# A change to a kernel

A Trainium2 kernel in raw Bass. Each change is traced through the code before it is run; then its result is given, and at the end why.

## The inputs

From the reference program:

~~~python
kernel_name = 'mk_prb_d1_jaxref_r8_14e9fd'
_drawn_inputs = setup_inputs
def setup_inputs(seed: int=0):
    np.random.seed(seed)
    _w = jnp.asarray
    def _L0_attn_setup():
        import jax, jax.numpy as jnp
        import numpy as np
        B, T = (4, 256)
        D_MODEL = 128
        N_HEADS = 8
        HEAD_DIM = 32
        KV_LRANK = 64
        def _orthogonalize_per_head(w):
            chunks = w.reshape(N_HEADS, HEAD_DIM, D_MODEL)
            def ns(m):
                A = m @ m.T
                Bm = 1.5 * jnp.eye(HEAD_DIM, dtype=m.dtype) - 0.5 * A
                return Bm @ m
            return jax.vmap(ns)(chunks).reshape(w.shape)
        key = jax.random.key(seed)
        ks = jax.random.split(key, 6)
        def lin(k, out_dim, in_dim):
            bound = 1.0 / np.sqrt(in_dim)
            return jax.random.uniform(k, (out_dim, in_dim), jnp.float32, -bound, bound)
        Wq = _orthogonalize_per_head(lin(ks[0], N_HEADS * HEAD_DIM, D_MODEL))
        return {'x': jax.random.normal(ks[1], (B, T, D_MODEL), jnp.float32), 'Wq': Wq, 'Wkv_down': lin(ks[2], KV_LRANK, D_MODEL), 'Wk_up': lin(ks[3], N_HEADS * HEAD_DIM, KV_LRANK), 'Wv_up': lin(ks[4], N_HEADS * HEAD_DIM, KV_LRANK), 'Wo': lin(ks[5], D_MODEL, N_HEADS * HEAD_DIM)}
    _L0_attn_in = _L0_attn_setup()
    def _L0_ffn_setup():
        import jax, jax.numpy as jnp
        import numpy as np
        TOP_K = 2
        key = jax.random.key(seed)
        ks = jax.random.split(key, 5)
        B, T, D, F, E = (2, 256, 128, 512, 8)
        x = jax.random.normal(ks[0], (B, T, D), dtype=jnp.float32)
        router_w = jax.random.normal(ks[1], (D, E + 1), dtype=jnp.float32) * 0.02
        router_b = jax.random.normal(ks[2], (E + 1,), dtype=jnp.float32) * 0.02
        w1 = jax.random.normal(ks[3], (E, D, F), dtype=jnp.float32) * 0.02
        w2 = jax.random.normal(ks[4], (E, F, D), dtype=jnp.float32) * 0.02
        return {'x': x, 'router_w': router_w, 'router_b': router_b, 'w1': w1, 'w2': w2}
    _L0_ffn_in = _L0_ffn_setup()
    _d = {'L0_attn_x': _L0_attn_in['x'], 'L0_attn_Wq': _L0_attn_in['Wq'], 'L0_attn_Wkv_down': _L0_attn_in['Wkv_down'], 'L0_attn_Wk_up': _L0_attn_in['Wk_up'], 'L0_attn_Wv_up': _L0_attn_in['Wv_up'], 'L0_attn_Wo': _L0_attn_in['Wo'], 'L0_ffn_router_w': _L0_ffn_in['router_w'], 'L0_ffn_router_b': _L0_ffn_in['router_b'], 'L0_ffn_w1': _L0_ffn_in['w1'], 'L0_ffn_w2': _L0_ffn_in['w2']}
    _x0 = _d['L0_attn_x']
    _d['L0_attn_x'] = jax.random.normal(jax.random.fold_in(jax.random.key(seed), 1), (4, 1024, 128), dtype=_x0.dtype)
    del _x0
    return _d
def setup_inputs(seed=0):
    import zlib
    import numpy as np
    out = dict(_drawn_inputs(seed))
    spreads = {}
    factors = {'L0_attn_Wq': 7.567,
     'L0_attn_Wkv_down': 7.632,
     'L0_attn_Wk_up': 7.562,
     'L0_attn_Wv_up': 6.046,
     'L0_attn_Wo': 6.062,
     'L0_ffn_router_b': 36.296,
     'L0_ffn_w1': 45.68,
     'L0_ffn_w2': 41.517,
     'L0_ffn_router_w': 8.0}
    for name, (base, spread) in spreads.items():
        noise = np.random.default_rng([zlib.crc32(name.encode()), seed]).standard_normal(out[name].shape)
        drawn = base * np.exp(spread * noise) if base else spread * noise
        out[name] = jnp.asarray(drawn.astype(out[name].dtype))
    for name, factor in factors.items():
        out[name] = (out[name] * factor).astype(out[name].dtype)
    return out
~~~

## The kernel

This version passes the check below. Parts that the changes do not touch are left out, as marked.

~~~python
import concourse.bass as bass
from concourse import mybir
from contextlib import ExitStack
B, T, D = 4, 1024, 128
H, HD, R = 8, 32, 64
E, F = 8, 512
N = B * T
W = 512
CH = N // W
TILES = N // 128
G = 4
KC = T // 128
FC = F // 128
E1 = E + 1
EPS = 1e-5
SCALE = HD ** -0.5
fp32 = mybir.dt.float32
f32r = mybir.dt.float32r
ALU = mybir.AluOpType
ACT = mybir.ActivationFunctionType
AX = mybir.AxisListType
MAXES = [("max", u) for u in range(G * 4 * 2)] + [("turn", 0)]
def projections(latent):
    lat = [("latent", j) for j in range(2)] if latent else []
    return lat + [(k, j) for j in range(2) for k in ("q", "k")] + [("v", j) for j in range(2)]
def cut(units, sizes):
    out, at = [], 0
    for s in sizes:
        out.append(units[at:at + s])
        at += s
    assert at == len(units)
    return out
def group_steps(g, last):
    nxt = [] if last and g == 1 else projections(latent=(g == 1))
    maxes = cut(MAXES, [5, 0, 4, 6, 6, 6, 6, 0])
    maxes[1], maxes[2] = nxt[:-2], nxt[-2:] + maxes[2]
    return maxes + ([[]] * 8 if last and g == 1 else cut(MAXES, [5, 5, 5, 5, 5, 5, 3, 0]))
def between(units):
    return [units[len(units) * j // 5:len(units) * (j + 1) // 5] for j in range(5)]
PROLOGUE = projections(latent=True) + MAXES
BATCH = [u for g in range(2) for s in group_steps(g, False) for u in s]
AUX_BATCH = len(BATCH)
assert AUX_BATCH % 2 == 0
TURNS = [n for n, u in enumerate(BATCH) if u[0] == "turn"]
LAST_SPLIT = [PROLOGUE.index(("q", 1))] + [n for n, u in enumerate(BATCH) if u == ("q", 1)]
def build(nc, xn_d, xT_d, wqT_d, wdT_d, wkT_d, wvT_d, woT_d, rw_d, rb_d, w1_d, w2_d, out_d):
    gates_d = nc.dram_tensor("gates_d", (E1 * TILES, 128), fp32, kind="Internal").ap()
    ctx = ExitStack()
    with ctx:
        def sb(name, shape, dt=fp32, at=ctx):
            return at.enter_context(nc.sbuf_tensor(name, shape, dt))
        def sem(name):
            return ctx.enter_context(nc.semaphore(name))
        ident = sb("ident", [128, 128])
        ones = sb("ones", [128, HD])
        xhi = sb("xhi", [D, N], f32r)
        xlo = sb("xlo", [D, N], f32r)
        acc = sb("acc", [D, N])
# ... lines 59 to 66 left out
        wo = sb("wo", [128, 2, D])
# ... lines 68 to 88 left out
        w1_hi = sb("w1_hi", [D, 2, F], f32r, at=early)
        w1_lo = sb("w1_lo", [D, 2, F], f32r, at=early)
# ... lines 91 to 98 left out
        qst = [sb(f"qst{i}", [3 * HD + 1, 2, G, W], f32r) for i in range(2)]
        kst = [sb(f"kst{i}", [3 * HD + 1, G, T], f32r) for i in range(2)]
# ... lines 101 to 106 left out
        P = [sb(f"P{i}", [128, G, W]) for i in range(4)]
# ... lines 108 to 112 left out
        rden = sb("rden", [128, W])
        on = sb("on", [128, W])
        ps = [ctx.enter_context(nc.psum_tensor(f"ps{i}", [128, 2, W], fp32)) for i in range(2)]
        aux = [ctx.enter_context(nc.psum_tensor(f"aux{i}", [128, W], fp32)) for i in range(2)]
        ps_o = ctx.enter_context(nc.psum_tensor("ps_o", [128, W], fp32))
        ps_d = ctx.enter_context(nc.psum_tensor("ps_d", [128, W], fp32))
        x_in = [sem(f"x_in{i}") for i in range(4)]
# ... lines 120 to 129 left out
        xlo_set = sem("xlo_set")
# ... lines 131 to 133 left out
        rec_done = sem("rec_done")
# ... lines 135 to 137 left out
        gates_turned = sem("gates_turned")
        gatesT_set = sem("gatesT_set")
# ... lines 140 to 145 left out
        gelu_done = sem("gelu_done")
        hlo_done = sem("hlo_done")
        down_done = sem("down_done")
        yg_done = sem("yg_done")
# ... lines 150 to 152 left out
        aux_ready = sem("aux_ready")
        aux_free = [sem(f"aux_free{i}") for i in range(2)]
# ... lines 155 to 158 left out
        st_ready = sem("st_ready")
        exp_done = sem("exp_done")
        pv_done = sem("pv_done")
        psum_done = sem("psum_done")
        den_done = sem("den_done")
        o_copied = sem("o_copied")
        on_done = sem("on_done")
        wo_done = sem("wo_done")
        attn_added = sem("attn_added")
        out_done = sem("out_done")
        PAIRS = E // 2
        ITEMS = 2 * CH
        STACK = 16 * 6 * G
        CONSTS = 16 * 10
        def split3(out, w_hi, w_lo, m_hi, m_lo, start, stop):
            nc.tensor.matmul(out, w_hi, m_lo, start=start, stop=False)
            nc.tensor.matmul(out, w_lo, m_hi, start=False, stop=False)
            return nc.tensor.matmul(out, w_hi, m_hi, start=False, stop=stop)
        def sections(eng, batch):
            batch(0, True, False)
            with eng.Fori(1, B - 1) as b:
                batch(b, False, False)
            batch(B - 1, False, True)
        def aux_at(b, local):
            return len(PROLOGUE) + AUX_BATCH * b + local
        def aux_bank(local):
            return (len(PROLOGUE) + local) % 2
        def aux_turn(b, local):
            return (AUX_BATCH // 2) * b + (len(PROLOGUE) + local) // 2
        def wait_unit_read(eng, b, local):
            eng.wait_ge(aux_free[aux_bank(local)], aux_turn(b, local) + 1)
        block = ctx.enter_context(nc.Block())
        @block.sync
        def _(sp):
# ... lines 193 to 213 left out
            def load_weights(e):
                sp.wait_ge(w_split, e)
                sp.dma_start(w1_f[:, :], w1_d[bass.ds(e, 1)].rearrange("e d f -> d (e f)")).then_inc(w_in, 16)
                sp.dma_start(w2_f[:, :, :],
                             w2_d[bass.ds(e, 1)].rearrange("e (c p) d -> p (e c) d", p=128)).then_inc(w_in, 16)
            def pair(p, last):
                for j in range(2):
                    if not (last and j == 1):
                        load_weights(2 * p + j + 1)
                if not last:
                    for j in range(2):
                        sp.wait_ge(yg_done, 2 + ITEMS * p + CH * (j + 1))
                        sp.dma_start(gbc[:, j, :], rows[bass.ds(2 * p + j + 2, 1)].rearrange("e n -> (e n)")
                                     .partition_broadcast(128)).then_inc(gbc_in[j], 16)
# ... lines 228 to 230 left out
            def stack(b, unit, n, par, old):
                for k in range(2):
                    wait_unit_read(sp, b, unit + k)
                if old:
                    sp.wait_ge(st_ready, 32 * n - 32)
                for h in range(G):
                    rows = slice(HD * h, HD * (h + 1))
                    for r, src in enumerate((k_hi, k_lo, k_hi)):
                        sp.dma_start(kst[par][HD * r:HD * (r + 1), h, :].bitcast(fp32),
                                     src[rows, :].bitcast(fp32)).then_inc(stacked[par], 16)
                    for r, src in enumerate((q_hi, q_hi, q_lo)):
                        sp.dma_start(qst[par][HD * r:HD * (r + 1), :, h, :].bitcast(fp32),
                                     src[rows, :].rearrange("p (a w) -> p a w", a=2)
                                     .bitcast(fp32)).then_inc(stacked[par], 16)
            def max_row(b, unit, k):
                wait_unit_read(sp, b, unit)
                par, half = (k % 4) // 2, k % 2
                sp.dma_start(qst[par][3 * HD:3 * HD + 1, half, :, :].rearrange("p h w -> p (h w)").bitcast(fp32),
                             maxT[:, k % 2, :].bitcast(fp32)).then_inc(max_in[k % 2], 16)
            def store(b):
                for half in range(2):
                    sp.wait_ge(attn_added, 4 * b + 3 + half)
                    at = T * b + W * half
                    sp.dma_start(out_d[:, bass.ds(at, W)], acc[:, bass.ds(at, W)]).then_inc(out_done, 16)
            sp.wait_ge(stack_ones, 2)
            stack(0, LAST_SPLIT[0] - len(PROLOGUE), 0, 0, False)
            max_row(0, -1, 0)
            def batch(b, first, last):
                stack(b, LAST_SPLIT[1], 2 * b + 1, 1, not first)
                max_row(b, TURNS[0], 1)
                max_row(b, TURNS[1], 2)
                if not first:
                    store(b - 1)
                if not last:
                    stack(b, LAST_SPLIT[2], 2 * b + 2, 0, True)
                max_row(b, TURNS[2] - (8 if last else 0), 3)
                if not last:
                    max_row(b, TURNS[3], 4)
            sections(sp, batch)
            store(B - 1)
            sp.wait_ge(out_done, 16 * CH)
        @block.gpsimd
        def _(pool):
# ... lines 274 to 282 left out
            def add_gated(m, i):
                pool.wait_ge(yg_done, 3 + m)
                cols = slice(W * i, W * (i + 1))
                nc.gpsimd.tensor_tensor(acc[:, cols], acc[:, cols], yg[:, i % 2, :], ALU.add).then_inc(yg_added, 1)
# ... lines 287 to 312 left out
            def pair_sum(i, k, j):
                J = 4 * i + j
                pool.wait_ge(exp_done, 16 * i + 4 * j + 4)
                if not (k == "first" and j == 0):
                    pool.wait_ge(den_done, J)
                a, c = P[(2 * j) % 4], P[(2 * j + 1) % 4]
                nc.gpsimd.tensor_tensor(Psum[:, :, :], a[:, :, :], c[:, :, :], ALU.add).then_inc(psum_done, 1)
            def batch(b, first, last):
                for k in range(4):
                    for j in range(4):
                        pair_sum(4 * b + k, "first" if first and k == 0 else k, j)
            sections(pool, batch)
        @block.scalar
        def _(act):
# ... lines 327 to 339 left out
            nc.scalar.copy(gatesT[:, :, :],
                           ps_d[0:3 * TILES, 0:384].rearrange("r (a t) -> r a t", a=3)).then_inc(gatesT_set, 1)
            def gelu(p, k):
                m = ITEMS * p + k
                for c in range(FC):
                    u = FC * m + c
                    act.wait_ge(up_done, u + 1)
                    if c == 0:
                        act.wait_ge(down_done, m + 1)
                    act.wait_ge(hlo_done, u + 1)
                    src = ps[c // 2][:, c % 2, :]
                    nc.scalar.activation(h_hi[:, k % 2, c, :], src, ACT.Gelu)
                    nc.scalar.activation(hf[:, c % 2, :], src, ACT.Gelu).then_inc(gelu_done, 1)
# ... lines 353 to 355 left out
            def exps(b, first, last):
                local, proj = 0, 0
                for g in range(2):
                    n = 2 * b + g
                    for s, units in enumerate(group_steps(g, last)):
                        i, c = 2 * n + s // 8, s % 8
                        for hp in range(2):
                            u = 16 * i + 2 * c + hp
                            act.wait_ge(st_ready, u + 1)
                            if not (first and g == 0 and s < 4):
                                act.wait_ge(pv_done, 8 * i + c - 3)
                                act.wait_ge(psum_done, 4 * i + c // 2 - 1)
                            nc.scalar.activation(P[c % 4][:, 2 * hp:2 * hp + 2, :], ps[hp][:, :, :], ACT.Exp,
                                                 scale=SCALE).then_inc(exp_done, 1)
                        if c == 0 and not (first and g == 0 and s == 0):
                            copy_o(i - 1, first and g == 0 and s == 8)
                        for kind, j in units:
                            project(b, g + 1, kind, j, aux_at(b, local), aux_bank(local))
                            local += 1
            def copy_o(i, start):
                act.wait_ge(pv_done, 8 * i + 8)
                if not start:
                    act.wait_ge(on_done, i)
                nc.scalar.copy(oT[:, :], ps_o[:, :]).then_inc(o_copied, 1)
            def project(b, g, kind, j, at, bank):
                cols, par = slice(W * j, W * (j + 1)), g % 2
                if kind not in ("q", "k", "latent", "v"):
                    return
                act.wait_ge(aux_ready, at + 1)
                if kind in ("q", "k"):
                    if j == 0 and b is not None:
                        act.wait_ge(stacked[1 - par], STACK * (b + 1))
                    dst = q_hi if kind == "q" else k_hi
                    nc.scalar.copy(dst[:, cols], aux[bank][:, :]).then_inc(hi_done, 1)
                elif kind == "latent":
                    nc.scalar.copy(lat[:, cols], aux[bank][0:R, :]).then_inc(aux_free[bank], 1)
                else:
                    nc.scalar.copy(v[par][:, 4 * j:4 * j + 4, :],
                                   aux[bank][:, :].rearrange("p (t d) -> p t d", t=4)).then_inc(aux_free[bank], 1)
            act.wait_ge(stack_ones, 2)
            for at, (kind, j) in enumerate(PROLOGUE):
                project(None, 0, kind, j, at, at % 2)
# ... lines 398 to 402 left out
        def _(dve):
            links = [0]
            def link(ins):
                links[0] += 1
                ins.then_inc(chain, 1)
                dve.wait_ge(chain, links[0])
# ... lines 409 to 486 left out
            def pair(p, last):
                for k in range(ITEMS):
                    m = ITEMS * p + k
                    for c in range(FC):
                        dve.wait_ge(gelu_done, 4 + FC * m + c + 1)
                        nc.vector.tensor_tensor(h_lo[:, k % 2, c, :], hf[:, c % 2, :],
                                                h_hi[:, k % 2, c, :].bitcast(fp32), ALU.subtract).then_inc(hlo_done, 1)
                    if k:
                        gate(p, k - 1)
                    if k % CH == 2 and not (last and k > CH):
                        split_weights(2 * p + k // CH + 1, (k // CH + 1) % 2)
                gate(p, ITEMS - 1)
# ... lines 499 to 502 left out
            def unit(b, g, k, kind, j, at, local):
                bank = aux_bank(local)
                if kind in ("max", "turn"):
                    dve.wait_ge(aux_ready, at + 1)
                if kind == "max":
                    nc.vector.reduce_max(halfmax[:, k % 2, j // 2, j % 2:j % 2 + 1], aux[bank][:, :],
                                         AX.X).then_inc(aux_free[bank], 1)
                    if j == 2 * 4 * G - 1:
                        wait_unit_read(dve, b, local - 1)
                        wait_unit_read(dve, b, local)
                        nc.vector.tensor_tensor(qmax[:, k % 2, :], halfmax[:, k % 2, :, 0], halfmax[:, k % 2, :, 1],
                                                ALU.max).then_inc(qmax_done, 1)
                elif kind == "turn":
                    if not (isinstance(b, int) and b == 0 and k < 2):
                        dve.wait_ge(max_in[k % 2], 16 * (2 * b + k // 2))
                    nc.vector.tensor_scalar(maxT[:, k % 2, :], aux[bank][0:G * 4, 0:128], -1.0, None,
                                            ALU.mult).then_inc(aux_free[bank], 1)
                elif kind in ("q", "k"):
                    hi, lo = (q_hi, q_lo) if kind == "q" else (k_hi, k_lo)
                    dve.wait_ge(hi_done, 4 * (2 * b + g) + 2 * j + (1 if kind == "q" else 2))
                    cols = slice(W * j, W * (j + 1))
                    nc.vector.tensor_tensor(lo[:, cols], aux[bank][:, :], hi[:, cols].bitcast(fp32),
                                            ALU.subtract).then_inc(aux_free[bank], 1)
            def normalise(i):
                dve.wait_ge(den_done, 4 * i + 4)
                nc.vector.reciprocal(rden[:, :], ps_d[:, :]).then_inc(rec_done, 1)
                dve.wait_ge(rec_done, i + 1)
                dve.wait_ge(o_copied, i + 1)
                nc.vector.tensor_tensor(on[:, :], oT[:, :], rden[:, :], ALU.mult).then_inc(on_done, 1)
            def add(i, at):
                dve.wait_ge(wo_done, i + 1)
                cols = bass.ds(at, W)
                nc.vector.tensor_tensor(acc[:, cols], acc[:, cols], ps_d[:, :], ALU.add).then_inc(attn_added, 1)
            def batch(b, first, last):
                local = 0
                for g in range(2):
                    n = 2 * b + g
                    for s, units in enumerate(group_steps(g, last)):
                        i, c, kb = 2 * n + s // 8, s % 8, 2 * g + s // 8
                        for kind, j in units:
                            unit(b, g + 1, kb + 1, kind, j, aux_at(b, local), local)
                            local += 1
                        if first and kb == 0:
                            continue
                        if c == 2:
                            normalise(i - 1)
                        if c == 3:
                            at = T * b + W * ((kb - 1) % 2) if kb else T * b - W
                            add(i - 1, at)
            dve.wait_ge(stack_ones, 2)
            for at, (kind, j) in enumerate(PROLOGUE):
                unit(0, 0, 0, kind, j, at, at - len(PROLOGUE))
            sections(dve, batch)
            normalise(4 * B - 1)
            add(4 * B - 1, N - W)
        @block.tensor
        def _(pe):
# ... lines 560 to 575 left out
            for a in range(3):
                last = nc.tensor.transpose(ps_d[0:3 * TILES, 128 * a:128 * a + 128],
# ... lines 578 to 580 left out
            def up(p, k):
                m, i, par = ITEMS * p + k, k % CH, k // CH
                if i == 0:
                    pe.wait_ge(w_split, 2 * p + par + 1)
                cols = slice(W * i, W * (i + 1))
                for c in range(FC):
                    pe.wait_ge(gelu_done, FC * m + c + 1)
                    w = slice(128 * c, 128 * c + 128)
                    split3(ps[c // 2][:, c % 2, :], w1_hi[:, par, w], w1_lo[:, par, w], xhi[:, cols], xlo[:, cols],
                           True, True).then_inc(up_done, 1)
            def down(p, k):
                m, par = ITEMS * p + k, k // CH
                pe.wait_ge(yg_done, m + 1)
                for c in range(FC):
                    pe.wait_ge(hlo_done, 2 + FC * m + c + 1)
                    last = split3(aux[k % 2][:, :], w2_hi[:, par, c, :], w2_lo[:, par, c, :], h_hi[:, k % 2, c, :],
                                  h_lo[:, k % 2, c, :], c == 0, c == FC - 1)
                last.then_inc(down_done, 1)
# ... lines 599 to 604 left out
            def unit(b, g, k, kind, j, local, start):
                out, par, b_of = aux[aux_bank(local)], g % 2, b + g // 2
                if not start:
                    wait_unit_read(pe, b, local - 2)
# ... lines 609 to 618 left out
                elif kind == "turn":
                    pe.wait_ge(qmax_done, 4 * b + k + 1)
                    nc.tensor.transpose(out[0:G * 4, 0:128], qmax[:, k % 2, :], ident[:, :]).then_inc(aux_ready, 1)
                elif kind == "latent":
                    toks = bass.ds(T * b_of + W * j, W)
# ... lines 624 to 639 left out
            def scores(b, i, k, c, hp, start):
                gp, half = k // 2, k % 2
                if not start:
                    pe.wait_ge(exp_done, 16 * i + 2 * c + hp - 1)
                if c == 0 and hp == 0:
                    pe.wait_ge(max_in[k % 2], 16 * (2 * b + k // 2 + 1))
                for x_ in range(2):
                    hh = 2 * hp + x_
                    last = nc.tensor.matmul(ps[hp][:, x_, :], kst[gp][:, hh, 128 * c:128 * c + 128],
                                            qst[gp][:, half, hh, :], start=True, stop=True)
                last.then_inc(st_ready, 1)
            def values(i, k, c, start):
                pe.wait_ge(exp_done, 16 * i + 2 * c + 2)
                gp = k // 2
                if c == 0:
                    if not start:
                        pe.wait_ge(o_copied, i)
                for h in range(G):
                    rows = slice(HD * h, HD * (h + 1))
                    last = nc.tensor.matmul(ps_o[rows, :], v[gp][:, c, rows], P[c % 4][:, h, :], start=(c == 0),
                                            stop=(c == KC - 1), skip_group_check=True)
                last.then_inc(pv_done, 1)
            def denominators(i, j, start):
                pe.wait_ge(psum_done, 4 * i + j + 1)
                if j == 0 and not start:
                    pe.wait_ge(attn_added, i)
                for h in range(G):
                    rows = slice(HD * h, HD * (h + 1))
                    last = nc.tensor.matmul(ps_d[rows, :], ones[:, :], Psum[:, h, :], start=(j == 0), stop=(j == 3),
                                            skip_group_check=True)
                last.then_inc(den_done, 1)
            def output(i, k):
                pe.wait_ge(on_done, i + 1)
                nc.tensor.matmul(ps_d[:, :], wo[:, k // 2, :], on[:, :], start=True, stop=True).then_inc(wo_done, 1)
            def lagging(i, k, c, first):
                k1 = (k - 1) % 4
                if c == 0:
                    if not first:
                        values(i - 1, k1, KC - 1, False)
                else:
                    values(i, k, c - 1, first)
                if c == 3 and not first:
                    output(i - 1, k1)
            def sums(i, k, c, first):
                if c in (4, 6):
                    denominators(i, c // 2 - 2, first)
                if c in (0, 2) and not first:
                    denominators(i - 1, c // 2 + 2, False)
            def batch(b, first, last):
                local = 0
                for g in range(2):
                    n = 2 * b + g
                    for s, units in enumerate(group_steps(g, last)):
                        i, c, k = 2 * n + s // 8, s % 8, 2 * g + s // 8
                        def beside(us):
                            nonlocal local
                            for kind, j in us:
                                unit(b, g + 1, k + 1, kind, j, local, False)
                                local += 1
                        places = between(units)
                        beside(places[0])
                        scores(b, i, k, c, 0, first and s == 0 and g == 0)
                        beside(places[1])
                        scores(b, i, k, c, 1, first and s == 0 and g == 0)
                        beside(places[2])
                        lagging(i, k, c, first and k == 0)
                        beside(places[3])
                        sums(i, k, c, first and k == 0)
                        beside(places[4])
            for at, (kind, j) in enumerate(PROLOGUE):
                if at < 2:
                    pe.wait_ge(yg_done, 2 + E * CH)
                unit(0, 0, 0, kind, j, at - len(PROLOGUE), at < 2)
# ... lines 713 to 717 left out
            output(i, 3)
def kernel(L0_attn_x, L0_attn_Wq, L0_attn_Wkv_down, L0_attn_Wk_up, L0_attn_Wv_up, L0_attn_Wo, L0_ffn_router_w,
# ... lines 720 to 738 left out
    ins = [nc.dram_tensor(k, a.shape, mybir.dt.from_np(a.dtype), kind="ExternalInput").ap()
           for k, a in arrays.items()]
    out = nc.dram_tensor("outT", (D, N), fp32, kind="ExternalOutput").ap()
# ... lines 742 to 745 left out
~~~

## The check

Each version is built for the chip and then run in the instruction-level simulator with its race detector on. The run must end, and the outputs must be finite and agree with the reference within bounds. A version can fail by a data race, a semaphore race, a deadlock, NaN or inf, wrong values, a read of memory that it has not written, or a refusal by the build. The simulator fills memory that was never written with NaN and refuses most reads of bytes that still belong to an earlier tile.

## Change 1, to the kernel above

~~~diff
--- before.py
+++ after.py
@@ -19,6 +19,7 @@
 ALU = mybir.AluOpType
 ACT = mybir.ActivationFunctionType
 AX = mybir.AxisListType
+AB = 3
 MAXES = [("max", u) for u in range(G * 4 * 2)] + [("turn", 0)]
 def projections(latent):
     lat = [("latent", j) for j in range(2)] if latent else []
@@ -32,17 +33,30 @@
     return out
 def group_steps(g, last):
     nxt = [] if last and g == 1 else projections(latent=(g == 1))
-    maxes = cut(MAXES, [5, 0, 4, 6, 6, 6, 6, 0])
-    maxes[1], maxes[2] = nxt[:-2], nxt[-2:] + maxes[2]
-    return maxes + ([[]] * 8 if last and g == 1 else cut(MAXES, [5, 5, 5, 5, 5, 5, 3, 0]))
-def between(units):
-    return [units[len(units) * j // 5:len(units) * (j + 1) // 5] for j in range(5)]
+    one = cut(MAXES, [5, 0, 5, 6, 6, 5, 6, 0])
+    one[1], one[2] = nxt[:-2], nxt[-2:] + one[2]
+    two = [[] for _ in range(8)] if last and g == 1 else cut(MAXES, [4, 4, 5, 5, 5, 5, 5, 0])
+    for steps in (one, two):
+        steps[5] = [("out", 0)] + steps[5]
+    return one + two
 PROLOGUE = projections(latent=True) + MAXES
-BATCH = [u for g in range(2) for s in group_steps(g, False) for u in s]
-AUX_BATCH = len(BATCH)
-assert AUX_BATCH % 2 == 0
-TURNS = [n for n, u in enumerate(BATCH) if u[0] == "turn"]
-LAST_SPLIT = [PROLOGUE.index(("q", 1))] + [n for n, u in enumerate(BATCH) if u == ("q", 1)]
+AUX_BATCH = sum(len(s) for g in range(2) for s in group_steps(g, False))
+assert AUX_BATCH % AB == 0
+def numbered(first, last):
+    at = len(PROLOGUE) - (not first)
+    for g in range(2):
+        for s, units in enumerate(group_steps(g, last)):
+            k, out = 2 * g + s // 8, []
+            for kind, j in units:
+                if not (first and k == 0 and kind == "out"):
+                    out.append((kind, j, at))
+                    at += 1
+            yield g, k, s % 8, out
+LAST_OUT = max(no for _, _, _, us in numbered(False, True) for _, _, no in us) + 1
+def places(units):
+    return [units[len(units) * j // 6:len(units) * (j + 1) // 6] for j in range(6)]
+def find(first, last, kind, j, k):
+    return next(no for _, kk, _, us in numbered(first, last) for t, jj, no in us if (t, jj, kk) == (kind, j, k))
 def build(nc, xn_d, xT_d, wqT_d, wdT_d, wkT_d, wvT_d, woT_d, rw_d, rb_d, w1_d, w2_d, out_d):
     gates_d = nc.dram_tensor("gates_d", (E1 * TILES, 128), fp32, kind="Internal").ap()
     ctx = ExitStack()
@@ -112,10 +126,11 @@
         oT = sb("oT", [128, W])
         rden = sb("rden", [128, W])
         on = sb("on", [128, W])
-        ps = [ctx.enter_context(nc.psum_tensor(f"ps{i}", [128, 2, W], fp32)) for i in range(2)]
-        aux = [ctx.enter_context(nc.psum_tensor(f"aux{i}", [128, W], fp32)) for i in range(2)]
+        st = [ctx.enter_context(nc.psum_tensor(f"st{i}", [128, W], fp32)) for i in range(3)]
+        aux = [ctx.enter_context(nc.psum_tensor(f"aux{i}", [128, W], fp32)) for i in range(AB)]
         ps_o = ctx.enter_context(nc.psum_tensor("ps_o", [128, W], fp32))
         ps_d = ctx.enter_context(nc.psum_tensor("ps_d", [128, W], fp32))
+        up_ps = st + [ps_d]
         x_in = [sem(f"x_in{i}") for i in range(4)]
         res_in = sem("res_in")
         const_in = sem("const_in")
@@ -151,7 +166,7 @@
         same_a = sem("same_a")
         stack_ones = sem("stack_ones")
         aux_ready = sem("aux_ready")
-        aux_free = [sem(f"aux_free{i}") for i in range(2)]
+        aux_free = [sem(f"aux_free{i}") for i in range(AB)]
         hi_done = sem("hi_done")
         qmax_done = sem("qmax_done")
         stacked = [sem(f"stacked{i}") for i in range(2)]
@@ -163,8 +178,6 @@
         den_done = sem("den_done")
         o_copied = sem("o_copied")
         on_done = sem("on_done")
-        wo_done = sem("wo_done")
-        attn_added = sem("attn_added")
         out_done = sem("out_done")
         PAIRS = E // 2
         ITEMS = 2 * CH
@@ -179,14 +192,11 @@
             with eng.Fori(1, B - 1) as b:
                 batch(b, False, False)
             batch(B - 1, False, True)
-        def aux_at(b, local):
-            return len(PROLOGUE) + AUX_BATCH * b + local
-        def aux_bank(local):
-            return (len(PROLOGUE) + local) % 2
-        def aux_turn(b, local):
-            return (AUX_BATCH // 2) * b + (len(PROLOGUE) + local) // 2
-        def wait_unit_read(eng, b, local):
-            eng.wait_ge(aux_free[aux_bank(local)], aux_turn(b, local) + 1)
+        ST = G * KC
+        def units_read(b, no):
+            return AUX_BATCH // AB * b + no // AB + 1
+        def wait_unit_read(eng, b, no):
+            eng.wait_ge(aux_free[no % AB], units_read(b, no))
         block = ctx.enter_context(nc.Block())
         @block.sync
         def _(sp):
@@ -228,11 +238,14 @@
             with sp.Fori(0, PAIRS - 1) as p:
                 pair(p, False)
             pair(PAIRS - 1, True)
-            def stack(b, unit, n, par, old):
-                for k in range(2):
-                    wait_unit_read(sp, b, unit + k)
+            def held(value):
+                return value if isinstance(value, int) else sp.snap(value)
+            def stack(b, no, n, par, old):
+                one, two, scored = held(units_read(b, no)), held(units_read(b, no + 1)), held(2 * ST * (n - 1))
+                sp.wait_ge(aux_free[no % AB], one)
+                sp.wait_ge(aux_free[(no + 1) % AB], two)
                 if old:
-                    sp.wait_ge(st_ready, 32 * n - 32)
+                    sp.wait_ge(st_ready, scored)
                 for h in range(G):
                     rows = slice(HD * h, HD * (h + 1))
                     for r, src in enumerate((k_hi, k_lo, k_hi)):
@@ -242,32 +255,35 @@
                         sp.dma_start(qst[par][HD * r:HD * (r + 1), :, h, :].bitcast(fp32),
                                      src[rows, :].rearrange("p (a w) -> p a w", a=2)
                                      .bitcast(fp32)).then_inc(stacked[par], 16)
-            def max_row(b, unit, k):
-                wait_unit_read(sp, b, unit)
+            def max_row(b, no, k):
+                wait_unit_read(sp, b, no)
                 par, half = (k % 4) // 2, k % 2
                 sp.dma_start(qst[par][3 * HD:3 * HD + 1, half, :, :].rearrange("p h w -> p (h w)").bitcast(fp32),
                              maxT[:, k % 2, :].bitcast(fp32)).then_inc(max_in[k % 2], 16)
-            def store(b):
-                for half in range(2):
-                    sp.wait_ge(attn_added, 4 * b + 3 + half)
-                    at = T * b + W * half
-                    sp.dma_start(out_d[:, bass.ds(at, W)], acc[:, bass.ds(at, W)]).then_inc(out_done, 16)
+            def store(b, no, half):
+                at = T * b + W * half if half == 0 or no == LAST_OUT else T * b - W
+                at, count = held(at), held(units_read(b, no))
+                sp.wait_ge(aux_free[no % AB], count)
+                sp.dma_start(out_d[:, bass.ds(at, W)], acc[:, bass.ds(at, W)]).then_inc(out_done, 16)
             sp.wait_ge(stack_ones, 2)
-            stack(0, LAST_SPLIT[0] - len(PROLOGUE), 0, 0, False)
-            max_row(0, -1, 0)
+            stack(0, PROLOGUE.index(("q", 1)), 0, 0, False)
+            max_row(0, len(PROLOGUE) - 1, 0)
             def batch(b, first, last):
-                stack(b, LAST_SPLIT[1], 2 * b + 1, 1, not first)
-                max_row(b, TURNS[0], 1)
-                max_row(b, TURNS[1], 2)
+                def no(kind, j, k):
+                    return find(first, last, kind, j, k)
+                stack(b, no("q", 1, 0), 2 * b + 1, 1, not first)
+                max_row(b, no("turn", 0, 0), 1)
                 if not first:
-                    store(b - 1)
+                    store(b, no("out", 0, 0), 1)
+                max_row(b, no("turn", 0, 1), 2)
                 if not last:
-                    stack(b, LAST_SPLIT[2], 2 * b + 2, 0, True)
-                max_row(b, TURNS[2] - (8 if last else 0), 3)
+                    stack(b, no("q", 1, 2), 2 * b + 2, 0, True)
+                max_row(b, no("turn", 0, 2), 3)
+                store(b, no("out", 0, 3), 0)
                 if not last:
-                    max_row(b, TURNS[3], 4)
+                    max_row(b, no("turn", 0, 3), 4)
             sections(sp, batch)
-            store(B - 1)
+            store(B - 1, LAST_OUT, 1)
             sp.wait_ge(out_done, 16 * CH)
         @block.gpsimd
         def _(pool):
@@ -312,7 +328,7 @@
                 nc.gpsimd.memset(kst[i][3 * HD:3 * HD + 1, :, :].bitcast(fp32), 1.0).then_inc(stack_ones, 1)
             def pair_sum(i, k, j):
                 J = 4 * i + j
-                pool.wait_ge(exp_done, 16 * i + 4 * j + 4)
+                pool.wait_ge(exp_done, ST * i + 8 * j + 8)
                 if not (k == "first" and j == 0):
                     pool.wait_ge(den_done, J)
                 a, c = P[(2 * j) % 4], P[(2 * j + 1) % 4]
@@ -347,43 +363,39 @@
                     if c == 0:
                         act.wait_ge(down_done, m + 1)
                     act.wait_ge(hlo_done, u + 1)
-                    src = ps[c // 2][:, c % 2, :]
+                    src = up_ps[c][:, :]
                     nc.scalar.activation(h_hi[:, k % 2, c, :], src, ACT.Gelu)
                     nc.scalar.activation(hf[:, c % 2, :], src, ACT.Gelu).then_inc(gelu_done, 1)
             with act.Fori(0, PAIRS) as p:
                 for k in range(ITEMS):
                     gelu(p, k)
             def exps(b, first, last):
-                local, proj = 0, 0
-                for g in range(2):
-                    n = 2 * b + g
-                    for s, units in enumerate(group_steps(g, last)):
-                        i, c = 2 * n + s // 8, s % 8
-                        for hp in range(2):
-                            u = 16 * i + 2 * c + hp
-                            act.wait_ge(st_ready, u + 1)
-                            if not (first and g == 0 and s < 4):
-                                act.wait_ge(pv_done, 8 * i + c - 3)
-                                act.wait_ge(psum_done, 4 * i + c // 2 - 1)
-                            nc.scalar.activation(P[c % 4][:, 2 * hp:2 * hp + 2, :], ps[hp][:, :, :], ACT.Exp,
-                                                 scale=SCALE).then_inc(exp_done, 1)
-                        if c == 0 and not (first and g == 0 and s == 0):
-                            copy_o(i - 1, first and g == 0 and s == 8)
-                        for kind, j in units:
-                            project(b, g + 1, kind, j, aux_at(b, local), aux_bank(local))
-                            local += 1
+                for g, k, c, units in numbered(first, last):
+                    i, start = 4 * b + k, first and k == 0
+                    for h in range(G):
+                        u = ST * k + G * c + h
+                        act.wait_ge(st_ready, 4 * ST * b + u + 1)
+                        if h == 0 and not (start and c < 4):
+                            act.wait_ge(pv_done, 8 * i + c - 3)
+                            act.wait_ge(psum_done, 4 * i + c // 2 - 1)
+                        nc.scalar.activation(P[c % 4][:, h, :], st[u % 3][:, :], ACT.Exp,
+                                             scale=SCALE).then_inc(exp_done, 1)
+                    if c == 0 and not start:
+                        copy_o(i - 1, first and k == 1)
+                    for kind, j, no in units:
+                        project(b, g + 1, kind, j, no)
             def copy_o(i, start):
                 act.wait_ge(pv_done, 8 * i + 8)
                 if not start:
                     act.wait_ge(on_done, i)
                 nc.scalar.copy(oT[:, :], ps_o[:, :]).then_inc(o_copied, 1)
-            def project(b, g, kind, j, at, bank):
-                cols, par = slice(W * j, W * (j + 1)), g % 2
+            def project(b, g, kind, j, no):
+                cols, par, bank = slice(W * j, W * (j + 1)), g % 2, no % AB
                 if kind not in ("q", "k", "latent", "v"):
                     return
-                act.wait_ge(aux_ready, at + 1)
+                act.wait_ge(aux_ready, AUX_BATCH * b + no + 1)
                 if kind in ("q", "k"):
-                    if j == 0 and b is not None:
+                    if j == 0 and g:
                         act.wait_ge(stacked[1 - par], STACK * (b + 1))
                     dst = q_hi if kind == "q" else k_hi
                     nc.scalar.copy(dst[:, cols], aux[bank][:, :]).then_inc(hi_done, 1)
@@ -394,7 +406,7 @@
                                    aux[bank][:, :].rearrange("p (t d) -> p t d", t=4)).then_inc(aux_free[bank], 1)
             act.wait_ge(stack_ones, 2)
             for at, (kind, j) in enumerate(PROLOGUE):
-                project(None, 0, kind, j, at, at % 2)
+                project(0, 0, kind, j, at)
             sections(act, exps)
             act.wait_ge(pv_done, 8 * 4 * B)
             act.wait_ge(on_done, 4 * B - 1)
@@ -500,16 +512,16 @@
             with dve.Fori(0, PAIRS - 1) as p:
                 pair(p, False)
             pair(PAIRS - 1, True)
-            def unit(b, g, k, kind, j, at, local):
-                bank = aux_bank(local)
-                if kind in ("max", "turn"):
-                    dve.wait_ge(aux_ready, at + 1)
+            def unit(b, g, k, kind, j, no):
+                bank = no % AB
+                if kind in ("max", "turn", "out"):
+                    dve.wait_ge(aux_ready, AUX_BATCH * b + no + 1)
                 if kind == "max":
                     nc.vector.reduce_max(halfmax[:, k % 2, j // 2, j % 2:j % 2 + 1], aux[bank][:, :],
                                          AX.X).then_inc(aux_free[bank], 1)
                     if j == 2 * 4 * G - 1:
-                        wait_unit_read(dve, b, local - 1)
-                        wait_unit_read(dve, b, local)
+                        wait_unit_read(dve, b, no - 1)
+                        wait_unit_read(dve, b, no)
                         nc.vector.tensor_tensor(qmax[:, k % 2, :], halfmax[:, k % 2, :, 0], halfmax[:, k % 2, :, 1],
                                                 ALU.max).then_inc(qmax_done, 1)
                 elif kind == "turn":
@@ -523,38 +535,43 @@
                     cols = slice(W * j, W * (j + 1))
                     nc.vector.tensor_tensor(lo[:, cols], aux[bank][:, :], hi[:, cols].bitcast(fp32),
                                             ALU.subtract).then_inc(aux_free[bank], 1)
+                elif kind == "out":
+                    add(b, k - 2, bank)
+            def invert(i, q):
+                if q == 0:
+                    dve.wait_ge(den_done, 4 * i + 4)
+                cols = slice(128 * q, 128 * q + 128)
+                ins = nc.vector.reciprocal(rden[:, cols], ps_d[:, cols])
+                if q == 3:
+                    ins.then_inc(rec_done, 1)
             def normalise(i):
-                dve.wait_ge(den_done, 4 * i + 4)
-                nc.vector.reciprocal(rden[:, :], ps_d[:, :]).then_inc(rec_done, 1)
                 dve.wait_ge(rec_done, i + 1)
                 dve.wait_ge(o_copied, i + 1)
                 nc.vector.tensor_tensor(on[:, :], oT[:, :], rden[:, :], ALU.mult).then_inc(on_done, 1)
-            def add(i, at):
-                dve.wait_ge(wo_done, i + 1)
-                cols = bass.ds(at, W)
-                nc.vector.tensor_tensor(acc[:, cols], acc[:, cols], ps_d[:, :], ALU.add).then_inc(attn_added, 1)
+            def add(b, k, bank):
+                cols = bass.ds(T * b + W * (k % 2), W) if k >= 0 else bass.ds(T * b - W, W)
+                nc.vector.tensor_tensor(acc[:, cols], acc[:, cols], aux[bank][:, :],
+                                        ALU.add).then_inc(aux_free[bank], 1)
             def batch(b, first, last):
-                local = 0
-                for g in range(2):
-                    n = 2 * b + g
-                    for s, units in enumerate(group_steps(g, last)):
-                        i, c, kb = 2 * n + s // 8, s % 8, 2 * g + s // 8
-                        for kind, j in units:
-                            unit(b, g + 1, kb + 1, kind, j, aux_at(b, local), local)
-                            local += 1
-                        if first and kb == 0:
-                            continue
-                        if c == 2:
-                            normalise(i - 1)
-                        if c == 3:
-                            at = T * b + W * ((kb - 1) % 2) if kb else T * b - W
-                            add(i - 1, at)
+                for g, k, c, units in numbered(first, last):
+                    i, start = 4 * b + k, first and k == 0
+                    for q, (kind, j, no) in enumerate(units):
+                        unit(b, g + 1, k + 1, kind, j, no)
+                        if c == 3 and not start and q < 4:
+                            invert(i - 1, q)
+                    if c == 3 and not start:
+                        for q in range(len(units), 4):
+                            invert(i - 1, q)
+                        normalise(i - 1)
             dve.wait_ge(stack_ones, 2)
             for at, (kind, j) in enumerate(PROLOGUE):
-                unit(0, 0, 0, kind, j, at, at - len(PROLOGUE))
+                unit(0, 0, 0, kind, j, at)
             sections(dve, batch)
-            normalise(4 * B - 1)
-            add(4 * B - 1, N - W)
+            i = 4 * B - 1
+            for q in range(4):
+                invert(i, q)
+            normalise(i)
+            unit(B - 1, 2, 5, "out", 0, LAST_OUT)
         @block.tensor
         def _(pe):
             pe.sem_inc(down_done, 2)
@@ -586,7 +603,7 @@
                 for c in range(FC):
                     pe.wait_ge(gelu_done, FC * m + c + 1)
                     w = slice(128 * c, 128 * c + 128)
-                    split3(ps[c // 2][:, c % 2, :], w1_hi[:, par, w], w1_lo[:, par, w], xhi[:, cols], xlo[:, cols],
+                    split3(up_ps[c][:, :], w1_hi[:, par, w], w1_lo[:, par, w], xhi[:, cols], xlo[:, cols],
                            True, True).then_inc(up_done, 1)
             def down(p, k):
                 m, par = ITEMS * p + k, k // CH
@@ -602,10 +619,10 @@
                     if k:
                         down(p, k - 1)
                 down(p, ITEMS - 1)
-            def unit(b, g, k, kind, j, local, start):
-                out, par, b_of = aux[aux_bank(local)], g % 2, b + g // 2
-                if not start:
-                    wait_unit_read(pe, b, local - 2)
+            def unit(b, g, k, kind, j, no):
+                out, par, b_of = aux[no % AB], g % 2, b + g // 2
+                if not (g == 0 and no < AB):
+                    wait_unit_read(pe, b, no - AB)
                 cols = slice(W * j, W * (j + 1))
                 if kind == "max":
                     hh, qt, kh = j // 8, (j // 2) % 4, j % 2
@@ -619,6 +636,10 @@
                 elif kind == "turn":
                     pe.wait_ge(qmax_done, 4 * b + k + 1)
                     nc.tensor.transpose(out[0:G * 4, 0:128], qmax[:, k % 2, :], ident[:, :]).then_inc(aux_ready, 1)
+                elif kind == "out":
+                    pe.wait_ge(on_done, 4 * b + k - 1)
+                    nc.tensor.matmul(out[:, :], wo[:, ((k - 2) % 4) // 2, :], on[:, :], start=True,
+                                     stop=True).then_inc(aux_ready, 1)
                 elif kind == "latent":
                     toks = bass.ds(T * b_of + W * j, W)
                     split3(out[0:R, :], wd_hi[:, :], wd_lo[:, :], xhi[:, toks], xlo[:, toks], True,
@@ -637,19 +658,16 @@
                         last = nc.tensor.matmul(out[:, 128 * q:128 * q + 128], lat[:, 128 * t:128 * t + 128],
                                                 wv[:, 128 * par:128 * par + 128], start=True, stop=True)
                     last.then_inc(aux_ready, 1)
-            def scores(b, i, k, c, hp, start):
-                gp, half = k // 2, k % 2
-                if not start:
-                    pe.wait_ge(exp_done, 16 * i + 2 * c + hp - 1)
-                if c == 0 and hp == 0:
+            def scores(b, k, c, h, first):
+                gp, half, u = k // 2, k % 2, ST * k + G * c + h
+                if not (first and u < 3):
+                    pe.wait_ge(exp_done, 4 * ST * b + {0: -2, 1: -1, 2: -3}.get(u, u - 3) + 1)
+                if c == 0 and h == 0:
                     pe.wait_ge(max_in[k % 2], 16 * (2 * b + k // 2 + 1))
-                for x_ in range(2):
-                    hh = 2 * hp + x_
-                    last = nc.tensor.matmul(ps[hp][:, x_, :], kst[gp][:, hh, 128 * c:128 * c + 128],
-                                            qst[gp][:, half, hh, :], start=True, stop=True)
-                last.then_inc(st_ready, 1)
+                nc.tensor.matmul(st[u % 3][:, :], kst[gp][:, h, 128 * c:128 * c + 128], qst[gp][:, half, h, :],
+                                 start=True, stop=True).then_inc(st_ready, 1)
             def values(i, k, c, start):
-                pe.wait_ge(exp_done, 16 * i + 2 * c + 2)
+                pe.wait_ge(exp_done, ST * i + G * c + G)
                 gp = k // 2
                 if c == 0:
                     if not start:
@@ -662,15 +680,12 @@
             def denominators(i, j, start):
                 pe.wait_ge(psum_done, 4 * i + j + 1)
                 if j == 0 and not start:
-                    pe.wait_ge(attn_added, i)
+                    pe.wait_ge(rec_done, i)
                 for h in range(G):
                     rows = slice(HD * h, HD * (h + 1))
                     last = nc.tensor.matmul(ps_d[rows, :], ones[:, :], Psum[:, h, :], start=(j == 0), stop=(j == 3),
                                             skip_group_check=True)
                 last.then_inc(den_done, 1)
-            def output(i, k):
-                pe.wait_ge(on_done, i + 1)
-                nc.tensor.matmul(ps_d[:, :], wo[:, k // 2, :], on[:, :], start=True, stop=True).then_inc(wo_done, 1)
             def lagging(i, k, c, first):
                 k1 = (k - 1) % 4
                 if c == 0:
@@ -678,44 +693,32 @@
                         values(i - 1, k1, KC - 1, False)
                 else:
                     values(i, k, c - 1, first)
-                if c == 3 and not first:
-                    output(i - 1, k1)
             def sums(i, k, c, first):
                 if c in (4, 6):
                     denominators(i, c // 2 - 2, first)
                 if c in (0, 2) and not first:
                     denominators(i - 1, c // 2 + 2, False)
             def batch(b, first, last):
-                local = 0
-                for g in range(2):
-                    n = 2 * b + g
-                    for s, units in enumerate(group_steps(g, last)):
-                        i, c, k = 2 * n + s // 8, s % 8, 2 * g + s // 8
-                        def beside(us):
-                            nonlocal local
-                            for kind, j in us:
-                                unit(b, g + 1, k + 1, kind, j, local, False)
-                                local += 1
-                        places = between(units)
-                        beside(places[0])
-                        scores(b, i, k, c, 0, first and s == 0 and g == 0)
-                        beside(places[1])
-                        scores(b, i, k, c, 1, first and s == 0 and g == 0)
-                        beside(places[2])
-                        lagging(i, k, c, first and k == 0)
-                        beside(places[3])
-                        sums(i, k, c, first and k == 0)
-                        beside(places[4])
+                for g, k, c, units in numbered(first, last):
+                    i, start = 4 * b + k, first and k == 0
+                    for place, us in enumerate(places(units)):
+                        for kind, j, no in us:
+                            unit(b, g + 1, k + 1, kind, j, no)
+                        if place < G:
+                            scores(b, k, c, place, first)
+                        elif place == G:
+                            lagging(i, k, c, start)
+                        else:
+                            sums(i, k, c, start)
+            pe.wait_ge(yg_done, 2 + E * CH)
             for at, (kind, j) in enumerate(PROLOGUE):
-                if at < 2:
-                    pe.wait_ge(yg_done, 2 + E * CH)
-                unit(0, 0, 0, kind, j, at - len(PROLOGUE), at < 2)
+                unit(0, 0, 0, kind, j, at)
             sections(pe, batch)
             i = 4 * B - 1
             values(i, 3, KC - 1, False)
             denominators(i, 2, False)
             denominators(i, 3, False)
-            output(i, 3)
+            unit(B - 1, 2, 5, "out", 0, LAST_OUT)
 def kernel(L0_attn_x, L0_attn_Wq, L0_attn_Wkv_down, L0_attn_Wk_up, L0_attn_Wv_up, L0_attn_Wo, L0_ffn_router_w,
            L0_ffn_router_b, L0_ffn_w1, L0_ffn_w2):
     import numpy as np
~~~

### Trace

1. Hunks in order.
   - Constants: `AB = 3`, new cuts, "out" units, `numbered`, `places` (six places), `LAST_OUT`.
   - PSUM: `ps` (2×2 banks) becomes `st0..2`; `aux` goes from 2 to 3 banks; `up_ps = st + [ps_d]`.
   - Semaphores: three `aux_free`; `wo_done` and `attn_added` go.
   - sync: `stack`, `max_row` and `store` use unit numbers; `stack` and `store` also use `held`.
   - gpsimd: `exp_done` threshold rescaled.
   - scalar: Gelu source `up_ps[c]`; one exp per head; `project` by `no`.
   - vector: "out" units, reciprocal in four parts, `add` from `aux`.
   - tensor: `up` into `up_ps`; unit wait `no - AB`; scores per head over three banks; new batch loop.

2. Numbering. `PROLOGUE` is 8 + 33 = 41 units. Both cuts sum to 33. Group 0 has 6 + 33 + 1 + 33 + 1 = 74 units and group 1 has 76, so `AUX_BATCH` = 150 and 150 % 3 = 0. The first batch starts at 41 and skips one "out", giving 149 units and ending before 190; batch 1 starts at 150 + 40 = 190. The last batch has 74 + 34 + 1 = 109 units from 40, so `LAST_OUT` = 149, global 599. The count `50*b + no//3 + 1` gives 200 there, the two-hundredth free of bank 2. The numbering agrees.

3. PSUM space: 3 + 3 + 1 + 1 = 8 banks of 2 KiB per partition, which is all of PSUM and no more.

4. Score rotation. Do the three `st` banks join correctly across batches? With u = 0..127, 125 uses bank 2, 126 bank 0 and 127 bank 1. The next batch's u = 0, 1, 2 therefore follow -2, -1, -3, exactly the table `{0: -2, 1: -1, 2: -3}`. Mid batch, u waits for exp u-3. Closed by `pe.wait_ge(exp_done, 4 * ST * b + {0: -2, 1: -1, 2: -3}.get(u, u - 3) + 1)`.

5. exps and P. `P[c % 4]` at h = 0 waits `pv_done` 8i+c-3 and `psum_done` 4i+c//2-1, the old counts. `pair_sum` waits ST·i + 8j + 8, that is eight exps per pair. `values` waits ST·i + 4c + 4. These agree with 32 exps per i.

6. halfmax. The final max waits for units `no - 1` and `no`; with three banks, is `no - 2` left open? All three are VectorE reduces, the Trainium skill's tensor page calls VectorE strict FIFO, and the wait on `no` follows a later instruction of the same queue. The same argument covers `rec_done`, incremented only on part q = 3.

7. The out path. At k, `unit` gets k+1: it waits `on_done` ≥ 4b+k, uses `wo` half ((k-1)%4)//2, and adds at half (k-1)%2, or at T·b-W for k = 0. `store(..., out k=3, 0)` then sends half 0, the next batch's out k=0 sends half 1, and `LAST_OUT` sends T·3+512. `on` is rewritten at the next step 3, after VectorE waited the out unit's `aux_ready`. `denominators(i, 0)` waits `rec_done` ≥ i before reusing `ps_d`. These match.

8. `up_ps[3]` is `ps_d`, which ScalarE reads into `gatesT`. Is the first `up` with c = 3 ordered behind that copy? The initial increments of `gelu_done` and the waits after the gate transposes lie in lines left out, so this stays undecided.

9. Three aux banks against unit order on TensorE. Batch 0, g = 0, k = 0, c = 1: `one[1]` holds q0, k0, q1, k1. Six places over 4 units give sizes 0, 1, 1, 0, 1, 1. Before the score of h = 3 only q0 and k0 are issued; they wait on units of step 0, freed by VectorE. Safe.

10. Batch 0, g = 1, k = 2, c = 1. `projections(latent=True)` has 8 units, so `one[1] = nxt[:-2]` has 6: latent0, latent1, q0, k0, q1, k1. Numbers: k = 0 has 33 + 6 = 39 units (out skipped) and k = 1 has 34, so k = 2 starts at 114; step 0 takes 114..118. Thus latent0 = 119, latent1 = 120, q0 = 121, k0 = 122. `places` with 6 units puts one unit in each place. TensorE's order becomes: latent0, score h0, latent1, score h1, q0, score h2, k0, score h3, q1, lagging, k1, sums.

11. Can k0 start? `if not (g == 0 and no < AB): wait_unit_read(pe, b, no - AB)` with g = 2 and no = 122 waits for unit 119: `aux_free[2]` ≥ 119//3 + 1 = 40. Unit 119 is latent0. Its only free is in ScalarE's `project`: `nc.scalar.copy(lat[:, cols], aux[bank][0:R, :]).then_inc(aux_free[bank], 1)`. VectorE's `unit` does nothing for "latent".

12. Does ScalarE reach that copy? In `exps`, `for h in range(G)` comes first: each h waits `st_ready` ≥ u + 1, and only after all four come `for kind, j, no in units: project(...)`. For h = 3, u = 64 + 4 + 3 = 71, so ScalarE waits `st_ready` ≥ 72. That increment belongs to score h3, issued by TensorE after k0. TensorE is held in k0 on `aux_free[2]` ≥ 40, so `st_ready` remains 71. ScalarE waits for TensorE and TensorE waits for ScalarE.

13. Could another increment free it? `aux_free[2]` rises once per unit on bank 2; unit 122 itself is next and has not run, so it stays at 39. `st_ready` is raised only by `scores`. The cycle holds on every schedule. Before the change, only latent0 and latent1 preceded the last score of a step, and q0, the first to wait on latent0, came after both scores, so ScalarE could always finish its exps.

14. Weighing. The cycle at batch 0, k = 2, c = 1 is certain from the printed lines. The `ps_d` question of step 8 would be met earlier in the run, but rests on unseen lines. The forecast is a hang, with TensorE held at unit 122 and ScalarE at exp 71.

Verdict before the run: it deadlocks (chance of passing: 3 in 100).

### Result

The version failed with a data race.

~~~text
PsumBankConflict: PSUM bank conflict (core 0): PE WRITE(ps_d) and the earlier Activation READ(ps_d) both use PSUM bank 7, partitions 0-31, and nothing orders them: the earlier instruction is Activation instruction #19 and engine PE is only synchronized with Activation instructions through #18.
Prior Instruction I-849 : ACT TensorCopy wait:S[gates_turned]>=1 out=[dt.float32@gatesT_set:[[384, 96], [1, 384]]] in=[dt.float32@ps_d_set:[[512, 96], [1, 384]]]  update:S[gatesT_set]++1
Current Instruction I-5200 :  PE Matmult wait:S[gelu_done]>=R[PE_tmp_5197] out=[dt.float32@ps_d_set:[[512, 128], [1, 512]]] in=[dt.float32r@xlo_set:[[4096, 128], [1, 512]], dt.float32r@w1_hi_set+384:[[1024, 128], [1, 128]]] start_tensor_calc=True stop_tensor_calc=False tile_size=(128, 128) tile_position=(0, 0) 
~~~

## Trying a fix

Step 8 left this open. The message sets a TensorE write of `ps_d` (`w1_hi` offset 384, so c = 3 of the first `up`) against ScalarE instruction 19, the copy into `gatesT`. At its wait, `gelu_done` >= 4 at m = 0, TensorE is ordered only through 18. `up_ps = st + [ps_d]` brought that bank into `up`. A wait on `gatesT_set` supplies the order, once, before the loop. Behind it stands the cycle of steps 10 to 13, and an earlier one in c = 2 of k = 0: seven units put index 3 before score h3, waiting on `v0`, which ScalarE frees only after that score's exp. At most `AB` units may precede the last score; capping `places` mends both cycles and keeps numbering and banks.

~~~diff
--- before.py
+++ after.py
@@ -55,5 +55,6 @@
 LAST_OUT = max(no for _, _, _, us in numbered(False, True) for _, _, no in us) + 1
 def places(units):
-    return [units[len(units) * j // 6:len(units) * (j + 1) // 6] for j in range(6)]
+    at = [min(len(units) * j // 6, AB) for j in range(G + 1)] + [len(units) * 5 // 6, len(units)]
+    return [units[at[j]:at[j + 1]] for j in range(6)]
 def find(first, last, kind, j, k):
     return next(no for _, kk, _, us in numbered(first, last) for t, jj, no in us if (t, jj, kk) == (kind, j, k))
@@ -596,4 +597,5 @@
             last.then_inc(gates_turned, 1)
             pe.wait_ge(xlo_set, CH)
+            pe.wait_ge(gatesT_set, 1)
             def up(p, k):
                 m, i, par = ITEMS * p + k, k % CH, k // CH
~~~

The `gatesT` copy needs only `gates_turned`, likely raised before `up`, so the new wait ends. With seven units the cuts become 0, 1, 2, 3, 3, 5, 7: the first three units wait on earlier steps only, and the rest follow score h3, when ScalarE can finish its exps. Unit order and counts stay. The remaining risk is a wait inside left-out unit lines or another hidden race in the attention part; passing is likely. Chance of passing: 82 in 100.

The patched version passed the check.

The run confirms that the race is gone and the program ends; it was not run on a chip. The fault is cured, though c = 0 to 2 now wait as well. No run tried the new wait without the `places` hunk, so the hangs remain traced, not shown. "At most `AB` units may precede the last score" is too broad: a fourth max unit is safe behind max units, which VectorE frees. The cap gives up that interleaving in six-unit steps. "Likely raised before `up`" was a guess that the patch settles: its context prints `last.then_inc(gates_turned, 1)` before `def up`. What ScalarE waits for ahead of the copy stays in left-out lines; that the program ends shows that those waits are met.

## Why change 1 failed

The deciding rule is in the message and the Trainium skill's PSUM page: two engines on one bank and quadrant need ordering. Before the change `up` stayed in `ps`, and `ps_d` was next written by `denominators`, after `psum_done`, which follows `exp_done` and so the copy. On a chip an overlap raises `PSUM_COLLISION` and corrupts reads, and an earlier write would replace the gates; whether they overlap in time was not run.

The trace in hindsight. Step 8 found the place but closed it as "undecided". It did not use `dve.wait_ge(gelu_done, 4 + FC * m + c + 1)` beside `pe.wait_ge(gelu_done, FC * m + c + 1)`: 4 against a first Gelu of 5 shows the wait is met by the initial count. Where that count is raised lies in left-out lines; the message shows that it does not order the copy before the write. Step 14 then put this earlier fault below the later hang.

The hang of steps 10 to 13 follows from the printed code but was not run. A hang of the same kind would come sooner, so step 14's place for it, unit 122 and exp 71, is wrong. Step 9 stopped at c = 1 and missed c = 2 of batch 0, k = 0: v0 is 50, v1 is 51, then maxes 52 and 53. Max 53 precedes score h3 and waits for unit 50. In the patched version it follows that score.

Step 6 rests on FIFO order together with a wait on a later instruction of the same queue. The Trainium skill's VectorE page says that queue order with no semaphore between does not make a read-after-write of two consecutive VectorE instructions safe; a semaphore or one intervening instruction was measured to suffice. Step 6 has the wait and the intervening instructions, so its conclusion is not what failed.

To carry over. When a change gives a PSUM bank a new access, list the accesses of other engines to the same bank and quadrants, reads and writes alike. For each wait that should order them, subtract the semaphore's initial count: a wait that the initial count meets orders nothing that comes after those first increments.
